# A change to a kernel

A Trainium2 kernel in Tile for eight cores. Each change is traced through the code before it is run; then its result is given, and at the end why.

## The inputs

From the reference program:

~~~python
kernel_name = 'mk_adj_resnorm_d4_adj_r2_1aa055'
~~~

The reference program's inputs, by name, type and shape, before any split over the cores:

~~~text
x: bfloat16 [8, 1024, 128]
adj: bfloat16 [8, 1024, 1024]
nodemask: bfloat16 [8, 1024]
L0_gnn_Wq: bfloat16 [128, 128]
L0_gnn_Wk: bfloat16 [128, 128]
L0_gnn_Wv: bfloat16 [128, 128]
L0_gnn_Wo: bfloat16 [128, 128]
L0_gnn_bo: bfloat16 [128]
L1_gnn_W_w: bfloat16 [128, 128]
L1_gnn_W_b: bfloat16 [128]
L1_gnn_a_w: bfloat16 [256]
L1_gnn_a_b: bfloat16 [1]
L2_gnn_W: bfloat16 [128, 128]
L2_gnn_bW: bfloat16 [128]
L2_gnn_wai: bfloat16 [1, 128]
L2_gnn_bai: bfloat16 [1]
L2_gnn_waj: bfloat16 [1, 128]
L2_gnn_baj: bfloat16 [1]
L3_gnn_W: bfloat16 [128, 128]
L3_gnn_b: bfloat16 [128]
~~~

## The kernel

This version passes the check below.

~~~python
import contextlib
import concourse.bass as bass
from concourse import mybir
from concourse.libnrt import PhysicalAddress, get_dma_mask_from_physical, logical_to_physical_core_id
from concourse.masks import make_identity
BF = mybir.dt.bfloat16
F32 = mybir.dt.float32
ACT = mybir.ActivationFunctionType
OP = mybir.AluOpType
PSUM = bass.MemoryType.PSUM
EPS = 1e-5
def input_shard_spec():
    ax = ("core_a", "core_b", "hbm")
    return {
        "x": (ax, None, None),
        "adj": (ax, None, None),
        "nodemask": (ax, None),
    }
def kernel(tc, ins, outs):
    nc = tc.nc
    out = outs[0]
    NB = 8
    pe, dve, act, pool = nc.tensor, nc.vector, nc.scalar, nc.gpsimd
    QBS = [(0, 1), (1, 2), (3, 2), (5, 2), (7, 1)]
    with contextlib.ExitStack() as es:
        cst = es.enter_context(tc.tile_pool(name="cst", bufs=1))
        big = es.enter_context(tc.tile_pool(name="big", bufs=1))
        wk = es.enter_context(tc.tile_pool(name="wk", bufs=2))
        sm = es.enter_context(tc.tile_pool(name="sm", bufs=4))
        ep = es.enter_context(tc.tile_pool(name="ep", bufs=9))
        pp = es.enter_context(tc.tile_pool(name="pp", bufs=9))
        psM = es.enter_context(tc.tile_pool(name="psM", bufs=1, space=PSUM))
        psA = es.enter_context(tc.tile_pool(name="psA", bufs=1, space=PSUM))
        ms = contextlib.ExitStack()
        ms.enter_context(tc.manual_schedule())
        x_nat = big.tile([128, NB, 128], BF, name="x_nat")
        nc.sync.dma_start(x_nat[:], ins["x"][0, :, :].rearrange("(p b) f -> p b f", b=NB))
        wn = [big.tile([128, 128], BF, name=f"wn{i}") for i in range(7)]
        wnames = ["L0_gnn_Wq", "L0_gnn_Wk", "L0_gnn_Wv", "L0_gnn_Wo", "L1_gnn_W_w", "L2_gnn_W", "L3_gnn_W"]
        act.dma_start(wn[1][:], ins[wnames[1]][:, :])
        act.dma_start(wn[0][:], ins[wnames[0]][:, :])
        act.preload_act_table_set("natural_log_exp_and_others")
        ident = cst.tile([128, 128], BF, name="ident")
        make_identity(nc, ident[:])
        cen = cst.tile([128, 128], BF, name="cen")
        pool.tensor_scalar(cen[:], ident[:], 1.0 / 128.0, None, op0=OP.subtract)
        av = ins["adj"][0, :, :].rearrange("(p b) j -> p b j", b=NB)
        an = [None] * NB
        for b0, nb in [(0, 1)]:
            t = big.tile([128, nb, 1024], BF, name=f"an{b0}")
            nc.sync.dma_start(t[:], av[:, b0:b0 + nb, :])
            for i in range(nb):
                an[b0 + i] = t[:, i, :]
        nc.sync.dma_start(wn[2][:], ins[wnames[2]][:, :])
        for b0, nb in [(1, 2), (3, 2), (5, 3)]:
            t = big.tile([128, nb, 1024], BF, name=f"an{b0}")
            nc.sync.dma_start(t[:], av[:, b0:b0 + nb, :])
            for i in range(nb):
                an[b0 + i] = t[:, i, :]
        for i in range(3, 7):
            nc.sync.dma_start(wn[i][:], ins[wnames[i]][:, :])
        cols = cst.tile([128, 8], BF, name="cols")
        nc.sync.dma_start(cols[:, 0:1], ins["L1_gnn_a_w"][128:256].unsqueeze(1))
        nc.sync.dma_start(cols[:, 1:2], ins["L2_gnn_wai"][0, :].unsqueeze(1))
        nc.sync.dma_start(cols[:, 2:3], ins["L2_gnn_waj"][0, :].unsqueeze(1))
        nc.sync.dma_start(cols[:, 3:4], ins["L2_gnn_bW"][:].unsqueeze(1))
        nc.sync.dma_start(cols[:, 4:5], ins["L2_gnn_bai"][:].partition_broadcast(128))
        nc.sync.dma_start(cols[:, 5:6], ins["L2_gnn_baj"][:].partition_broadcast(128))
        rows = cst.tile([1, 4, 128], BF, name="rows")
        for i, n in enumerate(["L0_gnn_bo", "L1_gnn_W_b", "L2_gnn_bW", "L3_gnn_b"]):
            nc.sync.dma_start(rows[:, i, :], ins[n][:].unsqueeze(0))
        pid = nc.sync.partition_id()
        nmask = cst.tile([128, NB], BF, name="nmask")
        nc.sync.dma_start(nmask[:], ins["nodemask"][0, :].rearrange("(p b) -> p b", b=NB))
        ones1 = cst.tile([1, 128], BF, name="ones1")
        dve.memset(ones1[:], 1.0)
        epst = cst.tile([128, 2], F32, name="epst")
        dve.memset(epst[:, 0:1], EPS)
        dve.memset(epst[:, 1:2], 1.0 + 1e-8)
        hmb = cst.tile([128, 8, 256], BF, name="hmb")
        hm = cst.tile([128, 8], F32, name="hm")
        dve.memset(hm[:], 1.0)
        pool.affine_select(out=hm[:], in_=hm[:], pattern=[[-16, 8]], compare_op=OP.is_ge, fill=0.0, base=0, channel_multiplier=1)
        pool.affine_select(out=hm[:], in_=hm[:], pattern=[[16, 8]], compare_op=OP.is_ge, fill=0.0, base=15, channel_multiplier=-1)
        dve.tensor_copy(hmb[:], hm[:].unsqueeze(2).to_broadcast([128, 8, 256]))
        wrm = cst.tile([128, 512], BF, name="wrm")
        dve.memset(wrm[:], 0.0)
        xT = [big.tile([128, 512], BF, name=f"xT{i}") for i in range(2)]
        wT = [big.tile([128, 132], BF, name=f"wT{i}") for i in range(7)]
        wqk = big.tile([128, 2, 128], BF, name="wqk")
        kT = [big.tile([128, 512], BF, name=f"kT{i}") for i in range(2)]
        qmp = tc.alloc_tile_pool(name="qmp", bufs=1)
        qm = [qmp.tile([128, 8, 128 * nb], BF, name=f"qm{i}") for i, (b0, nb) in enumerate(QBS)]
        vp = [big.tile([128, 4, 8, 17], BF, name=f"vp{i}") for i in range(2)]
        AT = big.tile([128, NB, 1024], BF, name="AT")
        WT = big.tile([128, NB, 1024], BF, name="WT")
        MT = big.tile([128, NB, 1024], BF, name="MT")
        hs = big.tile([128, NB, 129], F32, name="hs")
        y1 = big.tile([128, NB, 128], BF, name="y1")
        x1b = big.tile([128, NB, 128], F32, name="x1b")
        g1 = big.tile([128, NB, 130], BF, name="g1")
        bias_bc = cst.tile([128, 2, 128], F32, name="bias_bc")
        wTa = big.tile([128, 4, 132], BF, name="wTa")
        rowc = cst.tile([1, 3, 132], BF, name="rowc")
        def tr(ps_ap, in_ap):
            pe.transpose(ps_ap, in_ap, ident[:])
        def xTb(b):
            return xT[b // 4][:, (b % 4) * 128:(b % 4 + 1) * 128]
        def kTb(b):
            return kT[b // 4][:, (b % 4) * 128:(b % 4 + 1) * 128]
        psS = tc.alloc_tile_pool(name="psS", bufs=3, space=PSUM)
        pwm = psS.tile([128, 512], F32, name="pwm", tag="s")
        for _ in range(7):
            pe.matmul(pwm[:], lhsT=wrm[:, 0:128], rhs=wrm[:], start=True, stop=True)
        pw = psM.tile([128, 2, 128], BF, name="pw", tag="m")
        tr(pw[:, 0, :], wn[1][:])
        tr(pw[:, 1, :], wn[0][:])
        px0 = psA.tile([128, 4, 128], BF, name="px0", tag="acc")
        for b in range(4):
            tr(px0[:, b, :], x_nat[:, b, :])
        dve.tensor_copy(wqk[:], pw[:])
        dve.tensor_copy(xT[0][:, 0:128], px0[:, 0, :])
        act.copy(xT[0][:, 128:512], px0[:, 1:4, :].rearrange("p b f -> p (b f)"))
        pq = psM.tile([128, 128], F32, name="pq", tag="m")
        pe.matmul(pq[:], lhsT=wqk[:, 1, :], rhs=xTb(0), start=True, stop=True)
        pk = psS.tile([128, 512], F32, name="pk", tag="s")
        pe.matmul(pk[:, 0:128], lhsT=wqk[:, 0, :], rhs=xTb(0), start=True, stop=True)
        qs0 = wk.tile([128, 256], BF, name="qs0", tag="qs")
        dve.tensor_copy(qs0[:, 0:128], pq[:])
        act.copy(kT[0][:, 0:128], pk[:, 0:128])
        for h in range(2):
            dve.tensor_tensor(out=qm[0][:, 4 * h:4 * h + 4, :], in0=hmb[:, 4 * h:4 * h + 4, 0:128], in1=qs0[:, 0:128].unsqueeze(1).to_broadcast([128, 4, 128]), op=OP.mult)
        pe.matmul(pk[:, 128:512], lhsT=wqk[:, 0, :], rhs=xT[0][:, 128:512], start=True, stop=True)
        act.copy(kT[0][:, 128:512], pk[:, 128:512])
        px1 = psS.tile([128, 4, 128], BF, name="px1", tag="s")
        for b in range(4):
            tr(px1[:, b, :], x_nat[:, 4 + b, :])
        dve.tensor_copy(xT[1][:], px1[:].rearrange("p b f -> p (b f)"))
        def at_block(b):
            pt = psM.tile([128, 8, 128], BF, name="pt", tag="m")
            for c in range(8):
                tr(pt[:, c, :], an[b][:, c:1024:8])
            yield
            dst = AT[:, :, b * 128:(b + 1) * 128]
            dve.tensor_copy(dst, pt[:])
            dve.tensor_scalar(WT[:, :, b * 128:(b + 1) * 128], dst, 1e-6, None, op0=OP.add)
            yield
            yield
            dve.tensor_scalar(MT[:, :, b * 128:(b + 1) * 128], dst, 0.0, None, op0=OP.is_gt)
            yield
        def q_block(qi):
            b0, nb = QBS[qi]
            pq = psM.tile([128, 256], F32, name="pq", tag="m")
            for i in range(nb):
                pe.matmul(pq[:, i * 128:(i + 1) * 128], lhsT=wqk[:, 1, :], rhs=xTb(b0 + i), start=True, stop=True)
            yield
            qs = wk.tile([128, 256], BF, name="qs", tag="qs")
            dve.tensor_copy(qs[:, 0:128 * nb], pq[:, 0:128 * nb])
            yield
            yield
            dve.tensor_tensor(out=qm[qi][:], in0=hmb[:, :, 0:128 * nb], in1=qs[:, 0:128 * nb].unsqueeze(1).to_broadcast([128, 8, 128 * nb]), op=OP.mult)
            yield
        def k_half1():
            pk = psM.tile([128, 512], F32, name="pk", tag="m")
            pe.matmul(pk[:], lhsT=wqk[:, 0, :], rhs=xT[1][:], start=True, stop=True)
            yield
            dve.tensor_copy(kT[1][:], pk[:])
            yield
        def v_half(hf):
            if hf == 0:
                pw = psM.tile([128, 128], BF, name="pw", tag="m")
                tr(pw[:], wn[2][:])
                yield
                dve.tensor_copy(wT[2][:, 0:128], pw[:])
                yield
            pool.memset(vp[hf][:, :, :, 16:17], 1.0)
            pv = psM.tile([128, 4, 128], F32, name="pv", tag="m")
            for b in range(4):
                pe.matmul(pv[:, b, :], lhsT=xT[hf][:, b * 128:(b + 1) * 128], rhs=wT[2][:, 0:128], start=True, stop=True)
            yield
            dve.tensor_copy(vp[hf][:, :, :, 0:16], pv[:].rearrange("p b (h d) -> p b h d", d=16))
            yield
        wai_bc = cst.tile([128, 128], BF, name="wai_bc")
        bw_bc = cst.tile([128, 128], BF, name="bw_bc")
        wsum = cst.tile([128, 1], BF, name="wsum")
        va = cst.tile([128, 128], BF, name="va")
        cab = cst.tile([128, 2], F32, name="cab")
        def weights_a():
            pw2 = psM.tile([128, 4, 128], F32, name="pw2", tag="m")
            for i in range(4):
                pe.matmul(pw2[:, i, :], lhsT=wn[3 + i][:], rhs=(cen if i < 3 else ident)[:], start=True, stop=True)
            yield
            dve.tensor_copy(wTa[:, :, 0:128], pw2[:])
            pool.tensor_copy(wai_bc[:], cols[:, 1:2].to_broadcast([128, 128]))
            pool.tensor_copy(bw_bc[:], cols[:, 3:4].to_broadcast([128, 128]))
            pool.tensor_tensor(out=wsum[:], in0=cols[:, 1:2], in1=cols[:, 2:3], op=OP.add)
            rsum = cst.tile([1, 3], F32, name="rsum")
            dve.tensor_reduce(out=rsum[:], in_=rows[:, 0:3, :], axis=mybir.AxisListType.X, op=OP.add)
            pool.tensor_scalar(rsum[:], rsum[:], 1.0 / 128.0, None, op0=OP.mult)
            pool.memset(rowc[:], 0.0)
            for i in range(3):
                pool.tensor_scalar(rowc[:, i, 0:128], rows[:, i, :], rsum[:, i:i + 1], None, op0=OP.subtract)
            yield
        def weights_b():
            pr = psM.tile([128, 136], F32, name="pr", tag="m")
            pe.matmul(pr[:, 132:133], lhsT=wn[4][:], rhs=cols[:, 0:1], start=True, stop=True)
            pe.matmul(pr[:, 133:134], lhsT=wn[5][:], rhs=cols[:, 2:3], start=True, stop=True)
            pe.matmul(pr[:, 0:128], lhsT=wn[5][:], rhs=wai_bc[:], start=True, stop=True)
            pe.matmul(pr[:, 128:129], lhsT=bw_bc[:], rhs=wsum[:], start=True, stop=True)
            yield
            dve.tensor_copy(wTa[:, 1:3, 128], pr[:, 132:134])
            dve.tensor_copy(va[:], pr[:, 0:128])
            dve.tensor_copy(cab[:, 0:1], pr[:, 128:129])
            pool.tensor_tensor(out=cab[:, 1:2], in0=cols[:, 4:5], in1=cols[:, 5:6], op=OP.add)
            pool.tensor_tensor(out=cab[:, 1:2], in0=cab[:, 1:2], in1=cab[:, 0:1], op=OP.add)
            pool.tensor_scalar(cab[:, 1:2], cab[:, 1:2], -0.8, None, op0=OP.mult)
            pool.memset(g1[:, :, 129:130], 1.0)
            yield
            pb = psM.tile([128, 2, 128], F32, name="pb", tag="m")
            pe.matmul(pb[:, 0, :], lhsT=ones1[:], rhs=rowc[:, 1, 0:128], start=True, stop=True)
            pe.matmul(pb[:, 1, :], lhsT=ones1[:], rhs=rows[:, 3, :], start=True, stop=True)
            yield
            dve.tensor_copy(bias_bc[:], pb[:])
            yield
        st1 = cst.tile([128, NB, 6], F32, name="st1")
        rs1 = cst.tile([128, NB], F32, name="rs1")
        ef = cst.tile([128, NB], F32, name="ef")
        def post0(qi, acc):
            b0, nb = QBS[qi]
            bs = slice(b0, b0 + nb)
            r = sm.tile([128, 2, 8], F32, name="r", tag="r")
            dve.reciprocal(r[:, 0:nb, :], acc[:, 0:nb, :, 16])
            at = wk.tile([128, 2, 8, 16], BF, name="at", tag="at")
            dve.tensor_tensor(
                out=at[:, 0:nb].rearrange("p a h d -> p (a h) d"), in0=acc[:, 0:nb, :, 0:16].rearrange("p a h d -> p (a h) d"),
                in1=r[:, 0:nb].rearrange("p a h -> p (a h)").unsqueeze(2).to_broadcast([128, nb * 8, 16]), op=OP.mult)
            yield
            pt2 = psM.tile([128, 2, 128], BF, name="pt2", tag="m")
            for i in range(nb):
                tr(pt2[:, i, :], at[:, i, :, :].rearrange("p h d -> p (h d)"))
            yield
            atT = wk.tile([128, 2, 128], BF, name="atT", tag="atT")
            dve.tensor_copy(atT[:, 0:nb], pt2[:, 0:nb])
            yield
            po = psM.tile([128, 2, 128], F32, name="po", tag="m")
            for i in range(nb):
                pe.matmul(po[:, i, :], lhsT=xTb(b0 + i), rhs=cen[:], start=True, stop=False)
                pe.matmul(po[:, i, :], lhsT=ones1[:], rhs=rowc[:, 0, 0:128], start=False, stop=False)
                pe.matmul(po[:, i, :], lhsT=atT[:, i, :], rhs=wTa[:, 0, 0:128], start=False, stop=True)
            yield
            dve.tensor_copy(y1[:, bs, :], po[:, 0:nb])
            yield
            pt3 = psM.tile([128, 2, 128], BF, name="pt3", tag="m")
            for i in range(nb):
                tr(pt3[:, i, :], y1[:, b0 + i, :])
            yield
            yT = wk.tile([128, 2, 128], BF, name="yT", tag="yT")
            dve.tensor_copy(yT[:, 0:nb], pt3[:, 0:nb])
            mv = sm.tile([128, 2, 2], F32, name="mv", tag="mv")
            for i in range(nb):
                dve.bn_stats(out=st1[:, b0 + i, :], in_=y1[:, b0 + i, :])
            for i in range(nb):
                dve.bn_aggr(out=mv[:, i, :], in_=st1[:, b0 + i, :])
            yield
            ph = psM.tile([128, 2, 129], F32, name="ph", tag="m")
            for i in range(nb):
                pe.matmul(ph[:, i, :], lhsT=yT[:, i, :], rhs=wTa[:, 1, 0:129], start=True, stop=True)
            yield
            last = qi == len(QBS) - 1
            if not last:
                dve.tensor_copy(hs[:, bs, :], ph[:, 0:nb])
                src = hs[:, bs, :]
            else:
                src = ph
            yield
            if not last:
                yield
                yield
            act.activation(rs1[:, bs], mv[:, 0:nb, 1], ACT.Ln, bias=epst[:, 0:1])
            act.activation(rs1[:, bs], rs1[:, bs], ACT.Exp, scale=-0.5)
            for i in range(nb):
                act.activation(ef[:, b0 + i:b0 + i + 1], src[:, i, 128:129], ACT.Exp, scale=rs1[:, b0 + i:b0 + i + 1])
            for i in range(nb):
                b = b0 + i
                pool.tensor_scalar(x1b[:, b, :], y1[:, b, :], rs1[:, b:b + 1], None, op0=OP.mult)
                pool.tensor_tensor(out=x1b[:, b, :], in0=x1b[:, b, :], in1=bias_bc[:, 0, :], op=OP.add)
            yield
            if not last:
                yield
                yield
            for i in range(nb):
                b = b0 + i
                dve.tensor_scalar(g1[:, b, 0:128], src[:, i, 0:128], rs1[:, b:b + 1], ef[:, b:b + 1], op0=OP.mult, op1=OP.mult)
            (pool if not last else act).__getattribute__("tensor_copy" if not last else "copy")(g1[:, bs, 128], ef[:, bs])
            yield
        units = []
        for qi, (b0, nb) in enumerate(QBS):
            for kt in range(8):
                for g in range(nb):
                    units.append((qi, b0, nb, kt, g))
        NU = len(units)
        sc, pt_, accs = {}, {}, {}
        def emit_qk(u):
            qi, b0, nb, kt, g = units[u]
            nh = 8 // nb
            s = psS.tile([128, nh, 128 * nb], F32, name="s", tag="s")
            for w in range(2):
                hh = nh // 2
                pe.matmul(s[:, hh * w:hh * (w + 1), :], lhsT=kTb(kt), rhs=qm[qi][:, g * nh + hh * w:g * nh + hh * (w + 1), :], start=True, stop=True)
            sc[u] = s
        def emit_exp(u):
            qi, b0, nb, kt, g = units[u]
            nh = 8 // nb
            e = ep.tile([128, nh, 128 * nb], BF, name="e", tag="e")
            act.activation(e[:], sc.pop(u)[:], ACT.Exp, scale=0.25)
            pt_[u] = e
        def emit_wt(u, eng):
            qi, b0, nb, kt, g = units[u]
            nh = 8 // nb
            e = pt_[u]
            p = pp.tile([128, nh, 128 * nb], BF, name="p", tag="p")
            eng.tensor_tensor(
                out=p[:], in0=e[:],
                in1=WT[:, kt, b0 * 128:(b0 + nb) * 128].unsqueeze(1).to_broadcast([128, nh, 128 * nb]), op=OP.mult)
            pt_[u] = p
        def emit_av(u):
            qi, b0, nb, kt, g = units[u]
            nh = 8 // nb
            if kt == 0 and g == 0:
                accs[qi] = psA.tile([128, 2, 8, 17], F32, name="acc", tag="acc")
            acc = accs[qi]
            p = pt_.pop(u)
            for hh in range(nh):
                for i in range(nb):
                    pe.matmul(
                        acc[:, i, g * nh + hh, :], lhsT=p[:, hh, i * 128:(i + 1) * 128],
                        rhs=vp[kt // 4][:, kt % 4, g * nh + hh, :],
                        start=(kt == 0 and g == 0 and hh == 0 and i == 0), stop=(kt == 7), skip_group_check=True)
        bg = [at_block(0), k_half1(), q_block(1), v_half(0), v_half(1), at_block(1), at_block(2)]
        more = {8: [lambda: q_block(2), lambda: at_block(3), lambda: at_block(4), weights_a, weights_b],
                25: [lambda: q_block(3), lambda: at_block(5), lambda: at_block(6)],
                41: [lambda: q_block(4), lambda: at_block(7)]}
        def step_bg():
            while bg:
                try:
                    next(bg[0])
                    return
                except StopIteration:
                    bg.pop(0)
        ALAG = 6
        for u in range(3):
            emit_qk(u)
        step_bg()
        step_bg()
        step_bg()
        for u in range(NU + ALAG):
            if u < NU:
                emit_exp(u)
            if u and u + 2 < NU:
                emit_qk(u + 2)
            if u in more:
                bg.extend(f() for f in more[u])
            step_bg()
            if 0 <= u - 1 < NU:
                emit_wt(u - 1, pool if (u % 3 == 1 and 8 < u < NU - 6) else dve)
            step_bg()
            if u < 8:
                step_bg()
            if 0 <= u - ALAG < NU:
                ua = u - ALAG
                emit_av(ua)
                qi, b0, nb, kt, g = units[ua]
                if kt == 7 and g == nb - 1 and qi < len(QBS) - 1:
                    pg_ = post0(qi, accs[qi])
                    next(pg_)
                    bg.insert((1 if bg else 0) if qi else len(bg), pg_)
        while bg:
            step_bg()
        ms.close()
        psS.release()
        psL = es.enter_context(tc.tile_pool(name="psL", bufs=1, space=PSUM))
        ini = cst.tile([1, 2, 130], BF, name="ini")
        dve.memset(ini[:], 0.0)
        dve.memset(ini[:, :, 128:129], 1e-30)
        def new_acc(name, init):
            t = [psL.tile([128, 2, 130], F32, name=f"{name}{g}", tag=f"pa{g}") for g in range(4)]
            for g in range(4):
                pe.matmul(t[g][:], lhsT=ones1[:], rhs=init, start=True, stop=False, skip_group_check=True)
            return t
        def agg(pa, c, w, lhs, rhs, stop):
            for b in range(8):
                pe.matmul(pa[b // 2][:, b % 2, 0:w], lhsT=lhs(c, b), rhs=rhs, start=False, stop=stop, skip_group_check=True)
        zin = cst.tile([1, 2, 130], BF, name="zin")
        dve.memset(zin[:], 0.0)
        def ATb(c, b):
            return AT[:, c, b * 128:(b + 1) * 128]
        pa = new_acc("pa", zin[:])
        for _ in post0(len(QBS) - 1, accs[len(QBS) - 1]):
            pass
        for c in range(8):
            agg(pa, c, 130, ATb, g1[:, c, :], c == 7)
        x2 = big.tile([128, NB, 128], BF, name="x2")
        y2 = big.tile([128, NB, 128], BF, name="y2")
        g2 = big.tile([128, NB, 130], BF, name="g2")
        dis = cst.tile([128, NB], F32, name="dis")
        G = big.tile([128, 1024], BF, name="G")
        Fp = cst.tile([128, NB], F32, name="Fp")
        H = cst.tile([128, NB], F32, name="H")
        rd1 = cst.tile([128, NB], F32, name="rd1")
        ss2 = cst.tile([128, NB], F32, name="ss2")
        rs2 = cst.tile([128, NB], F32, name="rs2")
        db = big.tile([128, NB, 128], F32, name="db")
        x2T = big.tile([128, NB, 128], BF, name="x2T")
        def square(src, acc_):
            junk = wk.tile([128, 128], BF, name="junk", tag="junk", bufs=4)
            act.activation(junk[:], src, ACT.Square, accum_out=acc_)
        for g in range(4):
            bs = slice(2 * g, 2 * g + 2)
            dve.reciprocal(rd1[:, bs], pa[g][:, :, 128])
            for b in (2 * g, 2 * g + 1):
                dve.scalar_tensor_tensor(out=y2[:, b, :], in0=pa[g][:, b % 2, 0:128], scalar=rd1[:, b:b + 1], in1=x1b[:, b, :], op0=OP.mult, op1=OP.add)
                square(y2[:, b, :], ss2[:, b:b + 1])
            act.activation(rs2[:, bs], ss2[:, bs], ACT.Ln, scale=1.0 / 128.0, bias=epst[:, 0:1])
            act.activation(rs2[:, bs], rs2[:, bs], ACT.Exp, scale=-0.5)
            for b in (2 * g, 2 * g + 1):
                dve.tensor_scalar(x2[:, b, :], y2[:, b, :], rs2[:, b:b + 1], None, op0=OP.mult)
            pt = psL.tile([128, 2, 128], BF, name="pt", tag=f"x{g % 2}")
            for i in range(2):
                tr(pt[:, i, :], x2[:, 2 * g + i, :])
            dve.tensor_copy(x2T[:, bs, :], pt[:])
            if g % 2:
                pg = psA.tile([128, 512], F32, name="pg", tag="acc")
                pe.matmul(pg[:], lhsT=va[:], rhs=x2T[:, 2 * g - 2:2 * g + 2, :], start=True, stop=True)
                act.activation(G[:, (g // 2) * 512:(g // 2 + 1) * 512], pg[:], ACT.Exp, scale=-0.8, bias=cab[:, 1:2])
            pz = psM.tile([128, 2, 129], F32, name="pz", tag="m")
            for i in range(2):
                pe.matmul(pz[:, i, :], lhsT=ones1[:], rhs=rowc[:, 2, 0:129], start=True, stop=False)
                pe.matmul(pz[:, i, :], lhsT=x2T[:, 2 * g + i, :], rhs=wTa[:, 2, 0:129], start=False, stop=True)
            act.activation(Fp[:, bs], pz[:, :, 128], ACT.Exp, scale=0.2)
            act.activation(H[:, bs], pz[:, :, 128], ACT.Exp, scale=0.8)
            act.activation(g2[:, 2 * g, 0:128], pz[:, 0, 0:128], ACT.Copy, scale=Fp[:, 2 * g:2 * g + 1])
            dve.tensor_scalar(g2[:, 2 * g + 1, 0:128], pz[:, 1, 0:128], Fp[:, 2 * g + 1:2 * g + 2], None, op0=OP.mult)
            pool.tensor_copy(g2[:, bs, 128], Fp[:, bs])
        nH = cst.tile([128, NB], F32, name="nH")
        g2h = big.tile([128, NB, 130], BF, name="g2h")
        RELU = {1: pool, 2: dve, 4: pool, 5: dve, 7: dve}
        for c in RELU:
            pool.tensor_scalar(nH[:, c:c + 1], H[:, c:c + 1], -1.0, None, op0=OP.mult)
        for c in RELU:
            pool.tensor_scalar(g2h[:, c, 0:129], g2[:, c, 0:129], H[:, c:c + 1], None, op0=OP.mult)
        pa2 = new_acc("pb", ini[:])
        for c in range(8):
            t2 = ep.tile([128, 1024], BF, name="t2", tag="e")
            if c in RELU:
                act.activation(t2[:], G[:], ACT.Relu, bias=nH[:, c:c + 1])
            else:
                dve.tensor_scalar(t2[:], G[:], H[:, c:c + 1], None, op0=OP.max)
            p2 = pp.tile([128, 1024], BF, name="p2", tag="p")
            RELU.get(c, dve).tensor_tensor(out=p2[:], in0=t2[:], in1=MT[:, c, :], op=OP.mult)
            if c in RELU:
                agg(pa2, c, 129, lambda c, b: MT[:, c, b * 128:(b + 1) * 128], g2h[:, c, 0:129], False)
            agg(pa2, c, 129, lambda c, b: p2[:, b * 128:(b + 1) * 128], g2[:, c, 0:129], c == 7)
        for g in range(4):
            bs = slice(2 * g, 2 * g + 2)
            act.activation(dis[:, bs], pa[g][:, :, 129], ACT.Ln, bias=epst[:, 1:2])
        act.activation(dis[:], dis[:], ACT.Exp, scale=-0.5)
        for b in range(NB):
            pool.tensor_scalar(db[:, b, :], bias_bc[:, 1, :], dis[:, b:b + 1], None, op0=OP.mult)
        x3 = big.tile([128, NB, 128], BF, name="x3")
        y3 = big.tile([128, NB, 128], BF, name="y3")
        g3 = big.tile([128, NB, 128], BF, name="g3")
        ss3 = cst.tile([128, NB], F32, name="ss3")
        rs3 = cst.tile([128, NB], F32, name="rs3")
        rd3 = cst.tile([128, NB], F32, name="rd3")
        dr3 = cst.tile([128, NB], F32, name="dr3")
        mdis = cst.tile([128, NB], F32, name="mdis")
        y3T = big.tile([128, NB, 128], BF, name="y3T")
        pool.tensor_tensor(out=mdis[:], in0=dis[:], in1=nmask[:], op=OP.mult)
        for g in range(4):
            bs = slice(2 * g, 2 * g + 2)
            dve.reciprocal(rd3[:, bs], pa2[g][:, :, 128])
            for b in (2 * g, 2 * g + 1):
                dve.scalar_tensor_tensor(out=y3[:, b, :], in0=pa2[g][:, b % 2, 0:128], scalar=rd3[:, b:b + 1], in1=x2[:, b, :], op0=OP.mult, op1=OP.add)
                square(y3[:, b, :], ss3[:, b:b + 1])
            pt = psL.tile([128, 2, 128], BF, name="pt", tag=f"x{g % 2}")
            for i in range(2):
                tr(pt[:, i, :], y3[:, 2 * g + i, :])
            act.copy(y3T[:, bs, :], pt[:])
            act.activation(rs3[:, bs], ss3[:, bs], ACT.Ln, scale=1.0 / 128.0, bias=epst[:, 0:1])
            act.activation(rs3[:, bs], rs3[:, bs], ACT.Exp, scale=-0.5)
            pz = (psM if g % 2 else psA).tile([128, 2, 128], F32, name="pz", tag="m" if g % 2 else "acc")
            for i in range(2):
                pe.matmul(pz[:, i, :], lhsT=y3T[:, 2 * g + i, :], rhs=wTa[:, 3, 0:128], start=True, stop=True)
            dve.tensor_tensor(out=dr3[:, bs], in0=dis[:, bs], in1=rs3[:, bs], op=OP.mult)
            for b in (2 * g, 2 * g + 1):
                dve.scalar_tensor_tensor(out=g3[:, b, :], in0=pz[:, b % 2, :], scalar=dr3[:, b:b + 1], in1=db[:, b, :], op0=OP.mult, op1=OP.add)
                pool.tensor_scalar(x3[:, b, :], y3[:, b, :], rs3[:, b:b + 1], None, op0=OP.mult)
        x4 = [big.tile([128, 2, 128], BF, name=f"x4{g}") for g in range(4)]
        qmp.release()
        evp = es.enter_context(tc.tile_pool(name="evp", bufs=1))
        ev = [evp.tile([128, 7, 256], BF, name=f"ev{g}") for g in range(4)]
        ov = out[:, :, :].rearrange("r (p b) f -> p r (b f)", b=NB)
        y4 = big.tile([128, NB, 128], BF, name="y4")
        st4 = cst.tile([128, NB, 6], F32, name="st4")
        mv4 = cst.tile([128, NB, 2], F32, name="mv4")
        rs4 = cst.tile([128, NB], F32, name="rs4")
        with tc.collective(replica_groups=[list(range(8))], shared_outs=[e[:] for e in ev], sems=4) as cc:
            pa3 = new_acc("pc", zin[:])
            for c in range(8):
                agg(pa3, c, 128, ATb, g3[:, c, :], False)
                pe.matmul(pa3[c // 2][:, c % 2, 0:128], lhsT=ident[:], rhs=g3[:, c, :], start=False, stop=(c == 7), skip_group_check=True)
            for g in range(4):
                bs = slice(2 * g, 2 * g + 2)
                for b in (2 * g, 2 * g + 1):
                    rl = wk.tile([128, 128], BF, name="rl", tag="rl", bufs=4)
                    act.activation(rl[:], pa3[g][:, b % 2, 0:128], ACT.Relu, scale=mdis[:, b:b + 1])
                    dve.tensor_tensor(out=y4[:, b, :], in0=rl[:], in1=x3[:, b, :], op=OP.add)
                    dve.bn_stats(out=st4[:, b, :], in_=y4[:, b, :])
                    dve.bn_aggr(out=mv4[:, b, :], in_=st4[:, b, :])
                act.activation(rs4[:, bs], mv4[:, bs, 1], ACT.Ln, bias=epst[:, 0:1])
                act.activation(rs4[:, bs], rs4[:, bs], ACT.Exp, scale=-0.5)
                for b in (2 * g, 2 * g + 1):
                    dve.tensor_scalar(x4[g][:, b % 2, :], y4[:, b, :], mv4[:, b, 0:1], rs4[:, b:b + 1], op0=OP.subtract, op1=OP.mult)
                for arm in tc.SwitchCoreId([mybir.EngineType.Pool], n=128):
                    rank = arm.logical % 8
                    phys = [logical_to_physical_core_id(arm.logical - rank + q, arm.node_id_4, trn_type="TRN2") for q in range(8)]
                    masks = [get_dma_mask_from_physical(phys[q], phys[0]) for q in range(8)]
                    if rank:
                        pa_ = PhysicalAddress.from_phys(phys[0])
                        cc.remote_dma(ev[g][:, rank - 1, :], x4[g][:].rearrange("p b f -> p (b f)"), remote_sem=cc.sems[g],
                                      pid=pa_.pnc, routing_id=pa_.rid, dma_engine_mask=masks[rank])
                    else:
                        if g == 0:
                            cc.wait_entry_barrier(synchronizes=[])
                        cc.wait_inc(cc.sems[g], sum(bin(m).count("1") for m in masks[1:]), acquire=[ev[g][:]])
                with tc.If(pid == 0):
                    nc.sync.dma_start(ov[:, 0, g * 256:(g + 1) * 256], x4[g][:].rearrange("p b f -> p (b f)"))
                    nc.sync.dma_start(ov[:, 1:8, g * 256:(g + 1) * 256], ev[g][:])
~~~

## The check

Each version is built for the chip and then run in the instruction-level simulator with its race detector on. The run must end, and the outputs must be finite and agree with the reference within bounds. A version can fail by a data race, a semaphore race, a deadlock, NaN or inf, wrong values, a read of memory that it has not written, or a refusal by the build. The simulator fills memory that was never written with NaN and refuses most reads of bytes that still belong to an earlier tile. Tile gives a tile its slot at its first write; tiles of one tag take their slots in the order in which the code first writes them, while other ready work may be reordered; a deadlock over slots is found when the kernel is built.

## Change 1, to the kernel above

~~~diff
--- before.py
+++ after.py
@@ -21,7 +21,7 @@
     out = outs[0]
     NB = 8
     pe, dve, act, pool = nc.tensor, nc.vector, nc.scalar, nc.gpsimd
-    QBS = [(0, 1), (1, 2), (3, 2), (5, 2), (7, 1)]
+    QBS = [(0, 1), (1, 1), (2, 2), (4, 2), (6, 2)]
     with contextlib.ExitStack() as es:
         cst = es.enter_context(tc.tile_pool(name="cst", bufs=1))
         big = es.enter_context(tc.tile_pool(name="big", bufs=1))
@@ -30,6 +30,18 @@
         ep = es.enter_context(tc.tile_pool(name="ep", bufs=9))
         pp = es.enter_context(tc.tile_pool(name="pp", bufs=9))
         psM = es.enter_context(tc.tile_pool(name="psM", bufs=1, space=PSUM))
+        mbank = psM.tile([128, 2, 256], F32, name="mbank", tag="m")
+        turn = [0]
+        def half(shape, dt):
+            turn[0] ^= 1
+            v = mbank[:, turn[0], :]
+            n = 1
+            for d in shape[1:]:
+                n *= d
+            if dt is not F32:
+                v = v.bitcast(dt)
+            v = v[:, 0:n]
+            return v.rearrange("p (a b) -> p a b", b=shape[2]) if len(shape) == 3 else v
         psA = es.enter_context(tc.tile_pool(name="psA", bufs=1, space=PSUM))
         ms = contextlib.ExitStack()
         ms.enter_context(tc.manual_schedule())
@@ -112,7 +124,7 @@
         pwm = psS.tile([128, 512], F32, name="pwm", tag="s")
         for _ in range(7):
             pe.matmul(pwm[:], lhsT=wrm[:, 0:128], rhs=wrm[:], start=True, stop=True)
-        pw = psM.tile([128, 2, 128], BF, name="pw", tag="m")
+        pw = half([128, 2, 128], BF)
         tr(pw[:, 0, :], wn[1][:])
         tr(pw[:, 1, :], wn[0][:])
         px0 = psA.tile([128, 4, 128], BF, name="px0", tag="acc")
@@ -121,7 +133,7 @@
         dve.tensor_copy(wqk[:], pw[:])
         dve.tensor_copy(xT[0][:, 0:128], px0[:, 0, :])
         act.copy(xT[0][:, 128:512], px0[:, 1:4, :].rearrange("p b f -> p (b f)"))
-        pq = psM.tile([128, 128], F32, name="pq", tag="m")
+        pq = half([128, 128], F32)
         pe.matmul(pq[:], lhsT=wqk[:, 1, :], rhs=xTb(0), start=True, stop=True)
         pk = psS.tile([128, 512], F32, name="pk", tag="s")
         pe.matmul(pk[:, 0:128], lhsT=wqk[:, 0, :], rhs=xTb(0), start=True, stop=True)
@@ -136,21 +148,24 @@
         for b in range(4):
             tr(px1[:, b, :], x_nat[:, 4 + b, :])
         dve.tensor_copy(xT[1][:], px1[:].rearrange("p b f -> p (b f)"))
-        def at_block(b):
-            pt = psM.tile([128, 8, 128], BF, name="pt", tag="m")
-            for c in range(8):
-                tr(pt[:, c, :], an[b][:, c:1024:8])
-            yield
-            dst = AT[:, :, b * 128:(b + 1) * 128]
-            dve.tensor_copy(dst, pt[:])
-            dve.tensor_scalar(WT[:, :, b * 128:(b + 1) * 128], dst, 1e-6, None, op0=OP.add)
-            yield
-            yield
-            dve.tensor_scalar(MT[:, :, b * 128:(b + 1) * 128], dst, 0.0, None, op0=OP.is_gt)
-            yield
+        def at_block(b, eng=None):
+            for hf in range(2):
+                pt = half([128, 4, 128], BF)
+                for c in range(4):
+                    tr(pt[:, c, :], an[b][:, 4 * hf + c:1024:8])
+                yield
+                dve.tensor_copy(AT[:, 4 * hf:4 * hf + 4, b * 128:(b + 1) * 128], pt[:])
+                if hf:
+                    dve.tensor_scalar(WT[:, :, b * 128:(b + 1) * 128], AT[:, :, b * 128:(b + 1) * 128], 1e-6, None, op0=OP.add)
+                yield
+            if eng is None:
+                yield
+            (eng or dve).tensor_scalar(MT[:, :, b * 128:(b + 1) * 128], AT[:, :, b * 128:(b + 1) * 128], 0.0, None, op0=OP.is_gt)
+            if eng is None:
+                yield
         def q_block(qi):
             b0, nb = QBS[qi]
-            pq = psM.tile([128, 256], F32, name="pq", tag="m")
+            pq = half([128, 256], F32)
             for i in range(nb):
                 pe.matmul(pq[:, i * 128:(i + 1) * 128], lhsT=wqk[:, 1, :], rhs=xTb(b0 + i), start=True, stop=True)
             yield
@@ -161,24 +176,27 @@
             dve.tensor_tensor(out=qm[qi][:], in0=hmb[:, :, 0:128 * nb], in1=qs[:, 0:128 * nb].unsqueeze(1).to_broadcast([128, 8, 128 * nb]), op=OP.mult)
             yield
         def k_half1():
-            pk = psM.tile([128, 512], F32, name="pk", tag="m")
-            pe.matmul(pk[:], lhsT=wqk[:, 0, :], rhs=xT[1][:], start=True, stop=True)
-            yield
-            dve.tensor_copy(kT[1][:], pk[:])
-            yield
-        def v_half(hf):
-            if hf == 0:
-                pw = psM.tile([128, 128], BF, name="pw", tag="m")
+            for hf in range(2):
+                pk = half([128, 256], F32)
+                pe.matmul(pk[:], lhsT=wqk[:, 0, :], rhs=xT[1][:, hf * 256:(hf + 1) * 256], start=True, stop=True)
+                yield
+                dve.tensor_copy(kT[1][:, hf * 256:(hf + 1) * 256], pk[:])
+                yield
+        def v_quarter(q):
+            if q == 0:
+                pool.memset(vp[0][:, :, :, 16:17], 1.0)
+                pool.memset(vp[1][:, :, :, 16:17], 1.0)
+                pw = half([128, 128], BF)
                 tr(pw[:], wn[2][:])
                 yield
                 dve.tensor_copy(wT[2][:, 0:128], pw[:])
                 yield
-            pool.memset(vp[hf][:, :, :, 16:17], 1.0)
-            pv = psM.tile([128, 4, 128], F32, name="pv", tag="m")
-            for b in range(4):
-                pe.matmul(pv[:, b, :], lhsT=xT[hf][:, b * 128:(b + 1) * 128], rhs=wT[2][:, 0:128], start=True, stop=True)
-            yield
-            dve.tensor_copy(vp[hf][:, :, :, 0:16], pv[:].rearrange("p b (h d) -> p b h d", d=16))
+            hf, o = q // 2, 2 * (q % 2)
+            pv = half([128, 2, 128], F32)
+            for b in range(2):
+                pe.matmul(pv[:, b, :], lhsT=xT[hf][:, (o + b) * 128:(o + b + 1) * 128], rhs=wT[2][:, 0:128], start=True, stop=True)
+            yield
+            dve.tensor_copy(vp[hf][:, o:o + 2, :, 0:16], pv[:].rearrange("p b (h d) -> p b h d", d=16))
             yield
         wai_bc = cst.tile([128, 128], BF, name="wai_bc")
         bw_bc = cst.tile([128, 128], BF, name="bw_bc")
@@ -186,11 +204,14 @@
         va = cst.tile([128, 128], BF, name="va")
         cab = cst.tile([128, 2], F32, name="cab")
         def weights_a():
-            pw2 = psM.tile([128, 4, 128], F32, name="pw2", tag="m")
-            for i in range(4):
-                pe.matmul(pw2[:, i, :], lhsT=wn[3 + i][:], rhs=(cen if i < 3 else ident)[:], start=True, stop=True)
-            yield
-            dve.tensor_copy(wTa[:, :, 0:128], pw2[:])
+            for o in (0, 2):
+                pw2 = half([128, 2, 128], F32)
+                for i in range(2):
+                    pe.matmul(pw2[:, i, :], lhsT=wn[3 + o + i][:], rhs=(cen if o + i < 3 else ident)[:], start=True, stop=True)
+                yield
+                dve.tensor_copy(wTa[:, o:o + 2, 0:128], pw2[:])
+                if not o:
+                    yield
             pool.tensor_copy(wai_bc[:], cols[:, 1:2].to_broadcast([128, 128]))
             pool.tensor_copy(bw_bc[:], cols[:, 3:4].to_broadcast([128, 128]))
             pool.tensor_tensor(out=wsum[:], in0=cols[:, 1:2], in1=cols[:, 2:3], op=OP.add)
@@ -202,7 +223,7 @@
                 pool.tensor_scalar(rowc[:, i, 0:128], rows[:, i, :], rsum[:, i:i + 1], None, op0=OP.subtract)
             yield
         def weights_b():
-            pr = psM.tile([128, 136], F32, name="pr", tag="m")
+            pr = half([128, 136], F32)
             pe.matmul(pr[:, 132:133], lhsT=wn[4][:], rhs=cols[:, 0:1], start=True, stop=True)
             pe.matmul(pr[:, 133:134], lhsT=wn[5][:], rhs=cols[:, 2:3], start=True, stop=True)
             pe.matmul(pr[:, 0:128], lhsT=wn[5][:], rhs=wai_bc[:], start=True, stop=True)
@@ -216,7 +237,7 @@
             pool.tensor_scalar(cab[:, 1:2], cab[:, 1:2], -0.8, None, op0=OP.mult)
             pool.memset(g1[:, :, 129:130], 1.0)
             yield
-            pb = psM.tile([128, 2, 128], F32, name="pb", tag="m")
+            pb = half([128, 2, 128], F32)
             pe.matmul(pb[:, 0, :], lhsT=ones1[:], rhs=rowc[:, 1, 0:128], start=True, stop=True)
             pe.matmul(pb[:, 1, :], lhsT=ones1[:], rhs=rows[:, 3, :], start=True, stop=True)
             yield
@@ -235,14 +256,15 @@
                 out=at[:, 0:nb].rearrange("p a h d -> p (a h) d"), in0=acc[:, 0:nb, :, 0:16].rearrange("p a h d -> p (a h) d"),
                 in1=r[:, 0:nb].rearrange("p a h -> p (a h)").unsqueeze(2).to_broadcast([128, nb * 8, 16]), op=OP.mult)
             yield
-            pt2 = psM.tile([128, 2, 128], BF, name="pt2", tag="m")
+            yield
+            pt2 = half([128, 2, 128], BF)
             for i in range(nb):
                 tr(pt2[:, i, :], at[:, i, :, :].rearrange("p h d -> p (h d)"))
             yield
             atT = wk.tile([128, 2, 128], BF, name="atT", tag="atT")
             dve.tensor_copy(atT[:, 0:nb], pt2[:, 0:nb])
             yield
-            po = psM.tile([128, 2, 128], F32, name="po", tag="m")
+            po = half([128, 2, 128], F32)
             for i in range(nb):
                 pe.matmul(po[:, i, :], lhsT=xTb(b0 + i), rhs=cen[:], start=True, stop=False)
                 pe.matmul(po[:, i, :], lhsT=ones1[:], rhs=rowc[:, 0, 0:128], start=False, stop=False)
@@ -250,7 +272,7 @@
             yield
             dve.tensor_copy(y1[:, bs, :], po[:, 0:nb])
             yield
-            pt3 = psM.tile([128, 2, 128], BF, name="pt3", tag="m")
+            pt3 = half([128, 2, 128], BF)
             for i in range(nb):
                 tr(pt3[:, i, :], y1[:, b0 + i, :])
             yield
@@ -262,24 +284,24 @@
             for i in range(nb):
                 dve.bn_aggr(out=mv[:, i, :], in_=st1[:, b0 + i, :])
             yield
-            ph = psM.tile([128, 2, 129], F32, name="ph", tag="m")
-            for i in range(nb):
-                pe.matmul(ph[:, i, :], lhsT=yT[:, i, :], rhs=wTa[:, 1, 0:129], start=True, stop=True)
-            yield
             last = qi == len(QBS) - 1
-            if not last:
-                dve.tensor_copy(hs[:, bs, :], ph[:, 0:nb])
-                src = hs[:, bs, :]
-            else:
-                src = ph
-            yield
+            src = []
+            for i in range(nb):
+                ph = half([128, 129], F32)
+                pe.matmul(ph[:], lhsT=yT[:, i, :], rhs=wTa[:, 1, 0:129], start=True, stop=True)
+                src.append(ph[:])
+                if not last:
+                    yield
+                    dve.tensor_copy(hs[:, b0 + i, :], ph[:])
+                    src[i] = hs[:, b0 + i, :]
+                    yield
             if not last:
                 yield
                 yield
             act.activation(rs1[:, bs], mv[:, 0:nb, 1], ACT.Ln, bias=epst[:, 0:1])
             act.activation(rs1[:, bs], rs1[:, bs], ACT.Exp, scale=-0.5)
             for i in range(nb):
-                act.activation(ef[:, b0 + i:b0 + i + 1], src[:, i, 128:129], ACT.Exp, scale=rs1[:, b0 + i:b0 + i + 1])
+                act.activation(ef[:, b0 + i:b0 + i + 1], src[i][:, 128:129], ACT.Exp, scale=rs1[:, b0 + i:b0 + i + 1])
             for i in range(nb):
                 b = b0 + i
                 pool.tensor_scalar(x1b[:, b, :], y1[:, b, :], rs1[:, b:b + 1], None, op0=OP.mult)
@@ -290,7 +312,7 @@
                 yield
             for i in range(nb):
                 b = b0 + i
-                dve.tensor_scalar(g1[:, b, 0:128], src[:, i, 0:128], rs1[:, b:b + 1], ef[:, b:b + 1], op0=OP.mult, op1=OP.mult)
+                dve.tensor_scalar(g1[:, b, 0:128], src[i][:, 0:128], rs1[:, b:b + 1], ef[:, b:b + 1], op0=OP.mult, op1=OP.mult)
             (pool if not last else act).__getattribute__("tensor_copy" if not last else "copy")(g1[:, bs, 128], ef[:, bs])
             yield
         units = []
@@ -336,35 +358,56 @@
                         acc[:, i, g * nh + hh, :], lhsT=p[:, hh, i * 128:(i + 1) * 128],
                         rhs=vp[kt // 4][:, kt % 4, g * nh + hh, :],
                         start=(kt == 0 and g == 0 and hh == 0 and i == 0), stop=(kt == 7), skip_group_check=True)
-        bg = [at_block(0), k_half1(), q_block(1), v_half(0), v_half(1), at_block(1), at_block(2)]
-        more = {8: [lambda: q_block(2), lambda: at_block(3), lambda: at_block(4), weights_a, weights_b],
-                25: [lambda: q_block(3), lambda: at_block(5), lambda: at_block(6)],
-                41: [lambda: q_block(4), lambda: at_block(7)]}
+        bg = []
+        cur = []
+        def add(deadline, steps, gen):
+            bg.append([deadline, steps, gen])
+            bg.sort(key=lambda t: t[0])
         def step_bg():
-            while bg:
+            while cur or bg:
+                if not cur:
+                    cur.append(bg.pop(0))
                 try:
-                    next(bg[0])
-                    return
+                    next(cur[0][2])
+                    cur[0][1] -= 1
+                    return True
                 except StopIteration:
-                    bg.pop(0)
+                    cur.pop()
+            return False
+        def backlog():
+            return sum(max(t[1], 0) for t in cur + bg)
+        add(0, 4, at_block(0, pool))
+        add(2, 4, k_half1())
+        add(5, 4, q_block(1))
+        add(6, 4, v_quarter(0))
+        add(8, 2, v_quarter(1))
+        add(9, 4, at_block(1, pool))
+        add(10, 2, v_quarter(2))
+        add(12, 2, v_quarter(3))
+        start = {7: [(14, 4, lambda: q_block(2)), (16, 4, lambda: at_block(2, pool)), (17, 4, lambda: at_block(3, pool)),
+                     (19, 4, weights_a), (20, 4, weights_b)],
+                 17: [(30, 4, lambda: q_block(3)), (32, 6, lambda: at_block(4)), (33, 6, lambda: at_block(5))],
+                 33: [(46, 4, lambda: q_block(4)), (48, 6, lambda: at_block(6)), (49, 6, lambda: at_block(7))]}
+        post_deadline = {0: 28, 1: 38, 2: 56, 3: 70}
         ALAG = 6
         for u in range(3):
             emit_qk(u)
-        step_bg()
-        step_bg()
-        step_bg()
+        for _ in range(3):
+            step_bg()
         for u in range(NU + ALAG):
+            for d, n, f in start.get(u, ()):
+                add(d, n, f())
+            while any(t[0] <= u for t in cur + bg) and step_bg():
+                pass
             if u < NU:
                 emit_exp(u)
             if u and u + 2 < NU:
                 emit_qk(u + 2)
-            if u in more:
-                bg.extend(f() for f in more[u])
             step_bg()
             if 0 <= u - 1 < NU:
-                emit_wt(u - 1, pool if (u % 3 == 1 and 8 < u < NU - 6) else dve)
+                emit_wt(u - 1, pool if (u % 3 == 1 and 4 < u < NU - 6) else dve)
             step_bg()
-            if u < 8:
+            if backlog() > 14:
                 step_bg()
             if 0 <= u - ALAG < NU:
                 ua = u - ALAG
@@ -373,9 +416,9 @@
                 if kt == 7 and g == nb - 1 and qi < len(QBS) - 1:
                     pg_ = post0(qi, accs[qi])
                     next(pg_)
-                    bg.insert((1 if bg else 0) if qi else len(bg), pg_)
-        while bg:
-            step_bg()
+                    add(post_deadline[qi], 14 + 3 * nb, pg_)
+        while step_bg():
+            pass
         ms.close()
         psS.release()
         psL = es.enter_context(tc.tile_pool(name="psL", bufs=1, space=PSUM))
@@ -432,14 +475,17 @@
                 pg = psA.tile([128, 512], F32, name="pg", tag="acc")
                 pe.matmul(pg[:], lhsT=va[:], rhs=x2T[:, 2 * g - 2:2 * g + 2, :], start=True, stop=True)
                 act.activation(G[:, (g // 2) * 512:(g // 2 + 1) * 512], pg[:], ACT.Exp, scale=-0.8, bias=cab[:, 1:2])
-            pz = psM.tile([128, 2, 129], F32, name="pz", tag="m")
             for i in range(2):
-                pe.matmul(pz[:, i, :], lhsT=ones1[:], rhs=rowc[:, 2, 0:129], start=True, stop=False)
-                pe.matmul(pz[:, i, :], lhsT=x2T[:, 2 * g + i, :], rhs=wTa[:, 2, 0:129], start=False, stop=True)
-            act.activation(Fp[:, bs], pz[:, :, 128], ACT.Exp, scale=0.2)
-            act.activation(H[:, bs], pz[:, :, 128], ACT.Exp, scale=0.8)
-            act.activation(g2[:, 2 * g, 0:128], pz[:, 0, 0:128], ACT.Copy, scale=Fp[:, 2 * g:2 * g + 1])
-            dve.tensor_scalar(g2[:, 2 * g + 1, 0:128], pz[:, 1, 0:128], Fp[:, 2 * g + 1:2 * g + 2], None, op0=OP.mult)
+                b = 2 * g + i
+                pz = half([128, 129], F32)
+                pe.matmul(pz[:], lhsT=ones1[:], rhs=rowc[:, 2, 0:129], start=True, stop=False)
+                pe.matmul(pz[:], lhsT=x2T[:, b, :], rhs=wTa[:, 2, 0:129], start=False, stop=True)
+                act.activation(Fp[:, b:b + 1], pz[:, 128:129], ACT.Exp, scale=0.2)
+                act.activation(H[:, b:b + 1], pz[:, 128:129], ACT.Exp, scale=0.8)
+                if i == 0:
+                    act.activation(g2[:, b, 0:128], pz[:, 0:128], ACT.Copy, scale=Fp[:, b:b + 1])
+                else:
+                    dve.tensor_scalar(g2[:, b, 0:128], pz[:, 0:128], Fp[:, b:b + 1], None, op0=OP.mult)
             pool.tensor_copy(g2[:, bs, 128], Fp[:, bs])
         nH = cst.tile([128, NB], F32, name="nH")
         g2h = big.tile([128, NB, 130], BF, name="g2h")
@@ -488,7 +534,7 @@
             act.copy(y3T[:, bs, :], pt[:])
             act.activation(rs3[:, bs], ss3[:, bs], ACT.Ln, scale=1.0 / 128.0, bias=epst[:, 0:1])
             act.activation(rs3[:, bs], rs3[:, bs], ACT.Exp, scale=-0.5)
-            pz = (psM if g % 2 else psA).tile([128, 2, 128], F32, name="pz", tag="m" if g % 2 else "acc")
+            pz = half([128, 2, 128], F32) if g % 2 else psA.tile([128, 2, 128], F32, name="pz", tag="acc")
             for i in range(2):
                 pe.matmul(pz[:, i, :], lhsT=y3T[:, 2 * g + i, :], rhs=wTa[:, 3, 0:128], start=True, stop=True)
             dve.tensor_tensor(out=dr3[:, bs], in0=dis[:, bs], in1=rs3[:, bs], op=OP.mult)
~~~

### Trace

1. Hunks in order.
 - `QBS`: new query blocks, (1,1) moves early, (6,2) is last; touches `qm`, `units` and `post0`.
 - `mbank`: one [128,2,256] F32 tile in `psM`; `half` returns alternating halves, bitcast for BF.
 - `pw`, first `pq`: halves.
 - `at_block`: two passes of four transposes; MT optionally on Pool.
 - `q_block`, `k_half1`, `v_quarter`, `weights_a`, `weights_b`: halves, smaller pieces.
 - `post0`: an extra yield, halves, `ph` per block, `src` a list.
 - Scheduler: `cur`, `bg` with deadlines, `start`, `post_deadline`.
 - Tail: the layer-2 `pz` per block, the layer-3 `pz` on odd `g` through `half`.

2. Space and slots. `mbank` is 2*256*4 = 2048 bytes, one bank. Banks: psM 1, psA 1, psS 6 (3 slots of 2), total 8; later psL with pa0..3 and x0, x1 = 6 in its place, total 8. Does any `psM.tile` with tag "m" remain, which could wait for ever on a slot `mbank` holds? Going through the old uses: pw, pq, pt, pq, pk, pw, pv, pw2, pr, pb, pt2, po, pt3, ph, pz, pz. Each has a replacing hunk, so no second claimant exists.

3. Shapes. A half holds 256 F32 or, bitcast, 512 BF. Largest requests: [128,4,128] BF = 512; [128,256] F32 = 256; [128,2,128] F32 = 256; pr 136; ph and pz 129. The old `ph` [128,2,129] (258) would not fit, and it is the one that was split. `v[:, 0:n]` followed by the rearrange with b=shape[2] gives the expected 3-D view. Transposes still write BF into a BF view.

4. Is a half overwritten while live? Two calls later the same half returns. `step_bg` keeps one generator in `cur` until StopIteration, so generators do not interleave. Before `ms.close()` the only outside advance is `next(pg_)` on a new `post0`, and that runs only reciprocal and `at`, before any `half`. Within a generator each half is read before two more calls: at_block hf 0 is copied before hf 1; po is copied to y1 before pt3. For the last `post0`, nb is now 2, so two `ph` halves stay live to the `g1` line with no `half` call between. Program order is thus sound, and later overwrites are ordered by WAR tracking on the same tile.

5. Bank conflict: ACT or DVE may read half 0 while PE writes half 1, or ACT and DVE may read both. The Trainium skill's PSUM page says a bank × quadrant collides whatever the address. Both halves belong to one tensor, and Tile serializes any same-bank pair of two engines within a tensor. The split halves therefore do not overlap in time, which costs speed only.

6. Written-bits. The same page says `first_mm` clears the whole bank's bits, so a start in one half kills an open group in the other. Open groups: `po` (three matmuls) and layer-2 `pz` (two). In `po` the group is emitted with no yield inside, and it sits in the manual schedule. For `pz`, outside it, could `pz` of i=1 (start, which reads only ones1 and rowc) go between the two matmuls of i=0, the second of which waits on x2T? Two TensorE instructions on one bank of one tensor keep queue order under Tile, so the sequence is start(0), add(0), start(1), add(1). The finished half keeps its data, since only bits are cleared. A BF transpose also clears bits, again between finished groups only.

7. Deadlines for qk. Units: qi0 0..7, qi1 8..15, qi2 16..31, qi3 32..47, qi4 48..63; NU = 64. `emit_qk(u + 2)` comes after the deadline loop of trip u.
 - kT[1] first at unit 4, emitted at u=2; `add(2, 4, k_half1())` is drained at the start of u=2.
 - qm[1]: unit 8 at u=6, deadline 5.
 - qm[2]: unit 16 at u=14, deadline 14, added at 7.
 - qm[3]: unit 32 at u=30, deadline 30. qm[4]: unit 48 at u=46, deadline 46.
 The loop tests `cur + bg`, and an item leaves only on StopIteration, so its tail is emitted as well.

8. Deadlines for WT. `emit_wt(u - 1)`: block 0 at u=1 (deadline 0); block 1 with unit 8 at u=9 (9); blocks 2, 3 with unit 16 at u=17 (16, 17); 4, 5 with unit 32 at u=33 (32, 33); 6, 7 with unit 48 at u=49 (48, 49). All are met, with no margin in several.

9. Deadlines for AV, at u-6. kt 0 at u=6: `v_quarter(0)` deadline 6, which also fills the ones columns of both vp. kt 2 at u=8 (8), kt 4 at u=10 (10), kt 6 at u=12 (12). Indices: q=1 gives hf 0, o=2; q=3 gives hf 1, o=2. Every block is covered.

10. `post0` inputs. post0(0) joins at u=13 with deadline 28; weights_a and weights_b joined at u=7 with 19 and 20, so the sort puts them first and wTa, rowc, bias_bc are written earlier. Slots of `at` (bufs=2): posts start at u=13, 21, 37, 53. The third write needs post0(0)'s transposes, done by 28; the fourth needs post0(1)'s, done by 38. post0(4) runs after the drain. The acc of each qi is read by `next(pg_)` before the next acc is first written.

11. Values. `4 * hf + c:1024:8` has 128 entries and lands in AT[:, 4*hf+c]. WT and MT are formed after both passes. weights_a uses `wn[3 + o + i]` and cen for o+i < 3, as before. acc with nb=1 uses only index 0, and its single start is the first matmul. `H`, `Fp` and `g2` are written for every block. Pool's `is_gt` reads SBUF only, which the GPSIMD access rule permits.

12. Weighing. Riskiest access: the shared bank, where `pz` of i=1 could start while i=0 is open; same-bank queue order within one tensor closes it. Next come the exact deadlines, closed by `while any(t[0] <= u for t in cur + bg) and step_bg()`. What remains is the builder's acceptance of the bitcast view. The forecast is a pass.

Verdict before the run: it passes the check (chance of passing: 83 in 100).

### Result

The version passed the check.

## Why change 1 passed

A near version read memory that it had not written, or went out of bounds:

~~~text
concourse.bass_interp.WorkerFailure: Worker process crashed during simulation: 1 (exit code 1), 2 (exit code 1), 3 (exit code 1), 4 (exit code 1), 5 (exit code 1), 6 (exit code 1), 7 (exit code 1), 8 (exit code 1)
Worker 1 raised RuntimeError: Attempt to read data for sbuf tensor qm3_200 (id: 37) accessed memory that's uninitialized
(The other workers' errors are in this exception's `raised`, and on stderr.)
~~~

From that version to this one:

~~~diff
--- before.py
+++ after.py
@@ -359,33 +359,54 @@
                         rhs=vp[kt // 4][:, kt % 4, g * nh + hh, :],
                         start=(kt == 0 and g == 0 and hh == 0 and i == 0), stop=(kt == 7), skip_group_check=True)
-        bg = [at_block(0, pool), k_half1(), v_quarter(0), v_quarter(1), q_block(1), v_quarter(2), v_quarter(3), at_block(1, pool)]
-        more = {6: [lambda: q_block(2), lambda: at_block(2, pool), lambda: at_block(3, pool), weights_a, weights_b],
-                17: [lambda: q_block(3), lambda: at_block(4), lambda: at_block(5)],
-                33: [lambda: q_block(4), lambda: at_block(6), lambda: at_block(7)]}
+        bg = []
+        cur = []
+        def add(deadline, steps, gen):
+            bg.append([deadline, steps, gen])
+            bg.sort(key=lambda t: t[0])
         def step_bg():
-            while bg:
+            while cur or bg:
+                if not cur:
+                    cur.append(bg.pop(0))
                 try:
-                    next(bg[0])
-                    return
+                    next(cur[0][2])
+                    cur[0][1] -= 1
+                    return True
                 except StopIteration:
-                    bg.pop(0)
+                    cur.pop()
+            return False
+        def backlog():
+            return sum(max(t[1], 0) for t in cur + bg)
+        add(0, 4, at_block(0, pool))
+        add(2, 4, k_half1())
+        add(5, 4, q_block(1))
+        add(6, 4, v_quarter(0))
+        add(8, 2, v_quarter(1))
+        add(9, 4, at_block(1, pool))
+        add(10, 2, v_quarter(2))
+        add(12, 2, v_quarter(3))
+        start = {7: [(14, 4, lambda: q_block(2)), (16, 4, lambda: at_block(2, pool)), (17, 4, lambda: at_block(3, pool)),
+                     (19, 4, weights_a), (20, 4, weights_b)],
+                 17: [(30, 4, lambda: q_block(3)), (32, 6, lambda: at_block(4)), (33, 6, lambda: at_block(5))],
+                 33: [(46, 4, lambda: q_block(4)), (48, 6, lambda: at_block(6)), (49, 6, lambda: at_block(7))]}
+        post_deadline = {0: 28, 1: 38, 2: 56, 3: 70}
         ALAG = 6
         for u in range(3):
             emit_qk(u)
-        step_bg()
-        step_bg()
-        step_bg()
+        for _ in range(3):
+            step_bg()
         for u in range(NU + ALAG):
+            for d, n, f in start.get(u, ()):
+                add(d, n, f())
+            while any(t[0] <= u for t in cur + bg) and step_bg():
+                pass
             if u < NU:
                 emit_exp(u)
             if u and u + 2 < NU:
                 emit_qk(u + 2)
-            if u in more:
-                bg.extend(f() for f in more[u])
             step_bg()
             if 0 <= u - 1 < NU:
                 emit_wt(u - 1, pool if (u % 3 == 1 and 4 < u < NU - 6) else dve)
             step_bg()
-            if u < 8:
+            if backlog() > 14:
                 step_bg()
             if 0 <= u - ALAG < NU:
@@ -396,7 +417,7 @@
                     pg_ = post0(qi, accs[qi])
                     next(pg_)
-                    bg.insert((1 if bg else 0) if qi else len(bg), pg_)
-        while bg:
-            step_bg()
+                    add(post_deadline[qi], 14 + 3 * nb, pg_)
+        while step_bg():
+            pass
         ms.close()
         psS.release()
~~~

The weakest place is `emit_qk(u + 2)`: at `u=30` it emits unit 32, the first reader of `qm[3]`. Only `q_block(3)` writes that buffer, on its fourth resumption. What keeps it right is the deadline in `(30, 4, lambda: q_block(3))` together with the extra steps from `if backlog() > 14:`: by hand count the multiply is emitted at `u=22`. `while any(t[0] <= u for t in cur + bg) and step_bg():` is the backstop, which would exhaust that generator before `emit_qk` at `u=30` in any case. The deciding rule comes from the code and the message: the write must be emitted before the read.

The near version had a list in arrival order and two steps per trip after `u=7`. By hand count, it has 71 steps done before `emit_qk` at `u=30`. Ahead of `q_block(3)` stand 26 + 20 steps of earlier work, 15 of `post0(0)`, and 15 of `post0(1)`, put in at `u=21` by `bg.insert((1 if bg else 0) if qi else len(bg), pg_)`. That is 76, so the `qm[3]` multiply is step 80, at `u=34`. The message names `qm3_200` as uninitialized, which agrees. In this version `q_block(3)` is already in `cur` when `post0(1)` is added at `u=21`, so 61 steps stand ahead of `q_block(3)` instead of 76.

The opening kernel's list also lacked deadlines; its order passed its own run.

The trace in hindsight. Steps 7 to 9 decided it: each deadline was set against the first reader, and 30 for `qm[3]` is the one on which the near run stopped. Step 7 is wrong that `k_half1` is drained at the start of `u=2`: by hand count its last copy is emitted at `u=0`, and the deadlines are only the latest trips.

Step 3 is false: of `ph` it says "it is the one that was split". The layer-2 `pz`, also [128,2,129] = 258, was split too, as were `pt`, `pk`, `pv` and `pw2`.

Step 6 is false where it says of `po` that "it sits in the manual schedule": the last `post0` runs after `ms.close()`, and with `(6, 2)` it now has two `po` groups in one bank there, so its order needs the same argument as `pz`.

The step 12 ranking put the shared bank above the deadlines; the near run failed on a deadline. The run settles the bitcast view and the `pz` order for the simulator; the chip was not run. Step 6's order inside one `pz` group, like that between the two `po` groups of the last `post0`, rests on the TensorE queue alone: directly between two TensorE accesses to one bank of one tensor Tile adds nothing beyond queue order, and no printed line shows that order.

To carry over. When background producers are emitted by a step budget, count the steps queued ahead of each producer, inserted ones included, against the trip that emits its first reader.
